# A change to a kernel

A Trainium2 kernel in Tile. Each change is traced through the code before it is run; then its result is given, and at the end why.

## The inputs

The reference program's inputs, by name, type and shape:

~~~text
L0_attn_hidden_states: float32 [8, 512, 256]
L0_attn_attention_mask: float32 [4, 256]
L0_attn_rel_embeddings: float32 [128, 256]
L0_attn_Wq: float32 [256, 256]
L0_attn_bq: float32 [256]
L0_attn_Wk: float32 [256, 256]
L0_attn_bk: float32 [256]
L0_attn_Wv: float32 [256, 256]
L0_attn_bv: float32 [256]
L0_attn_Wo: float32 [256, 256]
L0_attn_bo: float32 [256]
L0_attn_ln_scale: float32 [256]
L0_attn_ln_bias: float32 [256]
L0_ffn_W1: float32 [1024, 256]
L0_ffn_b1: float32 [1024]
L0_ffn_W2: float32 [256, 1024]
L0_ffn_b2: float32 [256]
L0_ffn_scale: float32 []
L1_attn_Wqkv: float32 [768, 256]
L1_attn_bqkv: float32 [768]
L1_attn_Wproj: float32 [256, 256]
L1_attn_bproj: float32 [256]
L1_ffn_router_weight: float32 [32, 256]
L1_ffn_router_bias: float32 [32]
L1_ffn_gate_w: float32 [32, 128, 256]
L1_ffn_up_w: float32 [32, 128, 256]
L1_ffn_down_w: float32 [32, 256, 128]
L1_ffn_shared_gate_w: float32 [256, 256]
L1_ffn_shared_up_w: float32 [256, 256]
L1_ffn_shared_down_w: float32 [256, 256]
~~~

## The kernel

This version passes the check below. Parts that the changes do not touch are left out, as marked.

~~~python
from collections import deque
from contextlib import ExitStack
from functools import partial
from itertools import cycle
import numpy as np
import concourse.bass as bass
import concourse.tile as tile
from concourse import mybir
from concourse._compat import with_exitstack
from concourse.masks import make_identity
F32 = mybir.dt.float32
I32 = mybir.dt.int32
# ... lines 13 to 16 left out
PSUM = bass.MemoryType.PSUM
DRAM = bass.MemoryType.DRAM
P = 128
B, S, H = 8, 512, 256
NT = S // P
# ... lines 22 to 102 left out
NE = 32
TOPK = 4
ROUTE_SCALE = 2.5
LOW = -3.0e38
NTOK = B * S
NB = B * NT
NS = NTOK * TOPK // P + NE
# ... lines 110 to 129 left out
        on = self.pattern[self.n % len(self.pattern)]
# ... lines 131 to 135 left out
def _transpose_rows(nc, psum, evac, outT, tiles, ident):
    n = len(tiles)
    for k in range(NK):
        pt = psum.tile([P, S], F32, tag="misc", name="pt")
        for i, t in enumerate(tiles):
            nc.tensor.transpose(pt[:, i * P : (i + 1) * P], t[:, k * P : (k + 1) * P], ident)
        evac(outT[:, k, :], pt[:, : n * P])
def _l0_attention(nc, tc, a, x, ident, mhalf, carry, prefetch):
    with ExitStack() as ctx:
# ... lines 145 to 149 left out
        ps_t = pool("a_pst", 2, space=PSUM)
# ... lines 151 to 164 left out
        def misc(name):
            if now < 0:
                return ps_t.tile([P, S], F32, tag="pst", name=name)
            return ps_m.tile([P, S], F32, tag="misc", name=name)
        def busy(n, w):
            idle = misc("idle")
            for _ in range(n):
                nc.tensor.matmul(idle, w[:, :P], w[:, :S], start=True, stop=True)
        def turn(b, k):
            pt = misc("pt")
            for t in range(NT):
                nc.tensor.transpose(pt[:, t * P : (t + 1) * P], xns[b % 3][:, t, k * P : (k + 1) * P], ident)
# ... lines 177 to 199 left out
        def projection(b, g):
            pqs = {}
            def half(w, n, scale, part):
                if part == 0:
# ... lines 204 to 215 left out
                for m in (n, n + 1):
                    nc.scalar.activation(sm[b, g][m], pqs[n], AF.Identity, bias=bias[:, m, g : g + 1], scale=scale)
            return [partial(half, wq, 0, -SCALE), partial(half, wk, 2, 1.0)]
        first = projection(0, 0)
        with tc.tile_pool(name="a_pos", bufs=1) as pp:
# ... lines 221 to 267 left out
            def products():
                for (w, name), e0 in (((wq, "bq"), HD), ((wk, "bk"), HD + 2)):
                    for n, f in enumerate(ends):
                        e = e0 + n
                        for part in (w[:, 0], w[:, 1], b_rows[name]):
                            prod = pp.tile([P, NH, HD], F32, tag="prod", name="prod", bufs=4)
                            nc.gpsimd.tensor_tensor(prod, part[:, :, :HD], f, ALU.mult)
                            nc.vector.tensor_reduce(
                                part[:, :, e : e + 1].rearrange("p h e -> p (h e)"), prod, AX.X, ALU.add
# ... lines 277 to 279 left out
            def bias_columns(n, name, e):
# ... lines 281 to 283 left out
                for g in range(NG):
                    c = NG * n + g
                    nc.tensor.matmul(
                        pb[:, c : c + 1],
                        row[:, 4 * g : 4 * g + 4, :].rearrange("p h e -> p (h e)"),
                        ident[:, 0:1],
# ... lines 290 to 292 left out
            with tc.manual_schedule():
# ... lines 294 to 321 left out
                for _ in range(3):
# ... lines 323 to 329 left out
                for _ in some:
# ... lines 331 to 347 left out
        steps = [(b, g, i, p) for b in range(B) for g in range(NG) for i in range(NT) for p in range(2)]
        wins, totals = {}, {}
        reads, adds = [], []
        cns = {b: [] for b in range(B)}
# ... lines 352 to 407 left out
        def products(n):
# ... lines 409 to 412 left out
            def part(side_, c0, c1):
# ... lines 414 to 418 left out
            parts = [partial(part, side_, c0, c1) for side_, c0, c1 in ((0, 0, cut), (1, cut, S)) if c0 < c1]
            return scs, parts
        def near_keys(n, j, sc):
            i = steps[n][2]
            lo, hi, c0, c1 = near(i)
            for m in range(lo, hi):
                nc.tensor.matmul(
                    sc[:, m * P : (m + 1) * P],
                    wins[n + 2 * (m - i)][1][:, j, (i - m + 1) * P : (i - m + 2) * P],
                    ident,
# ... lines 429 to 433 left out
        def weights(n, j, sc):
# ... lines 435 to 440 left out
            nc.scalar.activation(e, e, AF.Exp, bias=low, scale=-1.0, accum_out=totals[b, g // 2][:, i, r : r + 1])
            return e
        def turned(es):
            banks = [ps_t.tile([P, S], F32, tag="pst", name="et_ps") for _ in range(2)]
            for j, e in enumerate(es):
                for m in range(NT):
                    for f, bank in enumerate(banks):
                        rs, c = slice(64 * f, 64 * f + 64), (j * NT + m) * 64
                        nc.tensor.transpose(bank[:, c : c + 64], e[rs, m * P : (m + 1) * P], ident[rs, rs])
# ... lines 450 to 453 left out
        def weigh(n, ets, part):
            b, g, i, _ = steps[n]
            odd = g % 2 == 1
            for m in range(2 * part, 2 * part + 2):
# ... lines 458 to 466 left out
            if part == 0 or i < NT - 1 or not odd:
# ... lines 468 to 477 left out
        def divide(b, c, wide):
            spread = ps_m.tile([P, S], F32, tag="misc", name="spread")
            for i in range(NT):
                nc.tensor.transpose(spread[:, i * P : (i + 1) * P], wide[:, i, :], ident)
            nc.vector.tensor_tensor(c, c, spread, ALU.mult)
            cns[b].append(c)
        def finish(b):
            xn = xns[b % 3]
            stats = []
            def out(t, bank, pool):
                po = bank("po")
                for g in range(NC):
                    nc.tensor.matmul(
                        po[:, :H], cns[b][g][:, t * P : (t + 1) * P], wo[:, g, :], start=g == 0, stop=g == NC - 1
                    )
                nc.vector.tensor_tensor(xn[:, t, :], xn[:, t, :], po[:, :H], ALU.add)
# ... lines 494 to 503 left out
        plan, quotients = {}, {b: deque() for b in range(B)}
# ... lines 505 to 507 left out
        for b in range(B):
# ... lines 509 to 513 left out
            if b + 1 == B:
                rest.extend(done)
                continue
# ... lines 517 to 521 left out
        with tc.manual_schedule():
# ... lines 523 to 531 left out
            for now in range(len(steps) + 3):
# ... lines 533 to 557 left out
                if n % 2 and len(ets) >= 4:
                    four = [ets.popleft() for _ in range(4)]
# ... lines 560 to 570 left out
class _FFN:
    def __init__(self, nc, tc, a, x, ident, mhalf, carry, dram, rows):
        self.nc, self.tc, self.a, self.x, self.ident, self.mhalf = nc, tc, a, x, ident, mhalf
# ... lines 574 to 577 left out
        self.scale = carry.tile([P, 1], F32, tag="scale", name="scale")
        self.token_rows = [dram.tile([16, H], F32, tag=f"token_rows{n}", name=f"token_rows{n}") for n in range(2)]
        self.xn, self.xnT, self.stats, self.w = {}, {}, {}, {}
    def constants(self, *_):
# ... lines 582 to 584 left out
        nc.sync.dma_start(self.scale, a["lora_scale"].partition_broadcast(P))
    def load(self, *_):
# ... lines 587 to 589 left out
    def load2(self, *_):
# ... lines 591 to 615 left out
    def even_rows(self, b, half, pool, tag):
        even = pool.tile([P, 4, H], F32, tag=tag, name="even")
        rows = self.token_rows[b % 2].rearrange("(i two) c -> two i c", two=2)[0]
        self.nc.sync.dma_start(even, rows[4 * half : 4 * half + 4].partition_broadcast(P))
        return even
    def spread_first(self, *_):
# ... lines 622 to 627 left out
    def turn(self, b, k, bank, pool):
# ... lines 629 to 633 left out
        for t in range(NT):
            nc.tensor.transpose(pt[:, t * P : (t + 1) * P], self.xn[b][:, t, k * P : (k + 1) * P], self.ident)
        self.evac(xnT[:, k, :], pt)
        if k == NK - 1:
            self.odd = self.carry.tile([P, NK, 8], F32, tag="odd", name="odd", bufs=2)
            nc.vector.tensor_scalar(self.odd, xnT[:, :, 2:17:2], self.scale, None, ALU.mult)
# ... lines 640 to 658 left out
    def run(self, rest, after):
        nc, tc, x, rows = self.nc, self.tc, self.x, self.rows
        with ExitStack() as ctx:
# ... lines 662 to 679 left out
            def output(b, t):
                po = ps_o.tile([P, S], F32, tag="pso", name="po")
                for f in range(NF):
                    nc.tensor.matmul(
                        po[:, :H], hT[:, f, t * P : (t + 1) * P], self.w[b][2][:, f, :], start=f == 0, stop=f == NF - 1
                    )
                nc.vector.tensor_tensor(x[b][:, t, :], x[b][:, t, :], po[:, :H], ALU.add)
            def fill(n):
                part = slice(n * NS // B, (n + 1) * NS // B)
                to = rows.rearrange("(s p) c -> p s c", p=P)[:, part]
                filled.append(nc.sync.dma_start(to, empty.unsqueeze(1).to_broadcast([P, NS // B, ROW])))
# ... lines 691 to 697 left out
            with tc.manual_schedule():
# ... lines 699 to 703 left out
                for b in range(B):
                    hT = sb.tile([P, NF, S], F32, tag="hT", name="hT")
                    for f in range(NF):
# ... lines 707 to 712 left out
                        if b == B - 1:
# ... lines 714 to 721 left out
                            continue
# ... lines 723 to 728 left out
                        elif f == 7 and b == B - 2:
# ... lines 730 to 732 left out
                    for t in range(NT):
                        output(b, t)
                        if b + 1 < B:
# ... lines 736 to 739 left out
def _halves(x, u):
    h, p = divmod(u, B // 2)
    return [x[2 * p + r][:, 2 * h + t, :] for r in range(2) for t in range(2)]
class _L1Inputs:
# ... lines 744 to 758 left out
    def measure(self, u):
        self.stats[u] = _batch_norm_stats(self.nc, self.wp, _halves(self.x, u), 1e-5, self.mhalf)
# ... lines 761 to 765 left out
    def norm(self, u):
        rstd, shift = self.stats.pop(u)
        xl = self.xl[u] = self.wp.tile([P, NT, H], F32, tag="xl", name="xl")
        for t, rows in enumerate(_halves(self.x, u)):
            self.nc.scalar.activation(
                xl[:, t, :], rows, AF.Identity, bias=shift[:, t : t + 1], scale=rstd[:, t : t + 1]
            )
def _l1(nc, tc, a, x, out, ident, mhalf, rows, results, filled, inputs, early):
    U = B
    seen = lambda u: 4 if u % 4 < 2 else 8
    with ExitStack() as ctx:
        pool = lambda name, bufs, **kw: ctx.enter_context(tc.tile_pool(name=name, bufs=bufs, **kw))
        routing, attention, banks = ExitStack(), ExitStack(), ExitStack()
        wp = routing.enter_context(tc.tile_pool(name="m_w", bufs=1, side="right"))
# ... lines 780 to 784 left out
        ps_o = banks.enter_context(tc.tile_pool(name="m_pso", bufs=1, space=PSUM))
        vec = nc.vector
        shares = early.tile([P, NB, TOPK], F32, tag="shares", name="shares")
# ... lines 788 to 809 left out
        rb, before, earlier, pages, through = (
            consts[n] for n in ("router_bias", "before", "earlier", "pages", "through")
        )
        dest = wp.tile([P, NB, TOPK], I32, tag="dest", name="dest")
# ... lines 814 to 819 left out
        pay = wp.tile([P, NT, TOPK, ROW], F32, tag="pay", name="pay")
# ... lines 821 to 823 left out
        room = wp.tile([NE, U + 1], F32, tag="room", name="room")
        nc.gpsimd.memset(room, 0.0)
# ... lines 826 to 833 left out
        def scatter(group, to, index, source, last):
            ins = nc.gpsimd.indirect_dma_start(
                to, bass.IndirectOffsetOnAxis(ap=index, axis=0), source, None, bounds_check=last
# ... lines 837 to 845 left out
        waiting = deque()
        def busy(n):
            idle = quick("idle")
            for _ in range(n):
# ... lines 850 to 855 left out
        prods, sums, sc, softs, values, turned = {}, {}, {}, {}, {}, {}
# ... lines 857 to 864 left out
        def turn1(u, c):
# ... lines 866 to 868 left out
            for t in range(NT):
                nc.tensor.transpose(pt[:, t * P : (t + 1) * P], inputs.xl[u][:, t, c * P : (c + 1) * P], ident)
# ... lines 871 to 898 left out
        def multiplied(u, m):
            n, r = of_row(u, m)
            p = prods[u, m] = ap.tile([P, NK, 2, S // 2], F32, tag="prod", name="prod", bufs=5)
            two = lambda w: w.rearrange("p c (r s) -> p c r s", r=2)
            vec.tensor_tensor(
                p, two(q[u]), two(k[n])[:, :, r, :].unsqueeze(2).to_broadcast([P, NK, 2, S // 2]), ALU.mult
            )
        def summed(u, g):
# ... lines 907 to 917 left out
            sums[u, g] = ap.tile([P, S], F32, tag="sum", name="sum")
            nc.scalar.copy(sums[u, g], ps)
        def scored(u, g):
# ... lines 921 to 923 left out
            for t in range(NT):
                nc.tensor.transpose(pt[:, t * P : (t + 1) * P], sums[u, g][:, t * P : (t + 1) * P], ident)
# ... lines 926 to 929 left out
        def softmax1(u):
# ... lines 931 to 934 left out
            nc.scalar.activation(s, s, AF.Exp, scale=HD**-0.5)
# ... lines 936 to 951 left out
        def gathered(u, m):
            if m == 0:
                turned[u] = [ps_o.tile([P, S], F32, tag=f"pso{c}", name=f"ao{c}") for c in range(NK)]
            w, last = values.pop((u, m)), m == seen(u) - 1
            for c, ps in enumerate(turned[u]):
                for t in range(NT):
                    nc.tensor.matmul(
                        ps[:, t * P : (t + 1) * P],
                        w[:, t, c * P : (c + 1) * P],
                        ident,
                        start=m == 0 and t == 0,
                        stop=last,
# ... lines 964 to 966 left out
            if last:
# ... lines 968 to 974 left out
        def biased(u):
            for r in range(2):
                two = two_tiles(u, r)
                vec.tensor_tensor(two, two, inputs.bproj.unsqueeze(1).to_broadcast([P, 2, H]), ALU.add)
        def projected(u, r):
            po = slow("po")
            for j in range(2):
                t = 2 * r + j
                for c in range(NK):
                    nc.tensor.matmul(
                        po[:, j * H : (j + 1) * H],
# ... lines 986 to 990 left out
            two = two_tiles(u, r).rearrange("p t c -> p (t c)")
            vec.tensor_tensor(two, two, po, ALU.add)
        xn, xT, stats, hids, chosen, scores_of, mores, tabs, ranked, tops = {}, {}, {}, {}, {}, {}, {}, {}, {}, {}
        def measure2(u):
            stats[u] = _batch_norm_stats(nc, sb, _halves(x, u), 1e-5, mhalf)
        def norm2(u):
# ... lines 997 to 1000 left out
            for t, part in enumerate(_halves(x, u)):
                if u + 1 == U and t % 2:
                    _normalize(vec, xn[u][:, t, :], part, mv, rstd, t)
                    continue
                nc.scalar.activation(
                    xn[u][:, t, :], part, AF.Identity, bias=shift[:, t : t + 1], scale=rstd[:, t : t + 1]
# ... lines 1007 to 1009 left out
        def turn2(u):
            xT[u] = (sb if u + 1 < U else keep).tile([P, NK, S], F32, tag="xT", name="xT", bufs=1)
            for c in range(NK):
                pt = quick("pt2")
                for t in range(NT):
                    nc.tensor.transpose(pt[:, t * P : (t + 1) * P], xn[u][:, t, c * P : (c + 1) * P], ident)
# ... lines 1016 to 1033 left out
        def route(u):
# ... lines 1035 to 1046 left out
            same = sb.tile([P, NT, 4, 4], F32, tag="same", name="same", bufs=1)
# ... lines 1048 to 1072 left out
            vec.memset(top[:, :, TOPK:], LOW)
# ... lines 1074 to 1087 left out
        def count(u):
# ... lines 1089 to 1094 left out
            vec.tensor_copy(room[:, u + 1 : u + 2], whole)
            more = sb.tile([NE, 1], F32, tag="more", name="more")
            vec.tensor_tensor(more, room[:, u + 1 : u + 2], room[:, u : u + 1], ALU.subtract)
            mores[u] = more
        def take(u):
# ... lines 1100 to 1102 left out
            nc.tensor.matmul(base, ones[:NE, :NE], room[:, u : u + 1], start=False, stop=True)
            yield
            tab = sb.tile([NE, 4], F32, tag="tab", name="tab")
            vec.tensor_tensor(tab[:, 0:1], base, room[:, u : u + 1], ALU.subtract)
            vec.tensor_copy(tab[:, 1:2], room[:, u : u + 1])
# ... lines 1108 to 1121 left out
        def send(u):
# ... lines 1123 to 1126 left out
            if u + 1 < U:
                for i in range(4):
                    nc.tensor.matmul(
                        by[:, i, :], tab[:, i : i + 1].to_broadcast([NE, P]), ident[:NE, :NE], start=True, stop=True
                    )
            else:
                own = sb.tile([NE, 4, NE], F32, tag="own", name="own", bufs=1)
                vec.tensor_tensor(
                    own,
                    ident[:NE, :NE].unsqueeze(1).to_broadcast([NE, 4, NE]),
# ... lines 1137 to 1154 left out
            slot = sb.tile([P, NT, TOPK], I32, tag="slot", name="slot")
            vec.tensor_scalar(slot, top[:, :, :TOPK], 1.0, None, ALU.subtract)
            for i in range(TOPK):
# ... lines 1158 to 1163 left out
            eq = sb.tile([P, NT, TOPK, NE], F32, tag="eq", name="eq", bufs=1)
            vec.tensor_tensor(
                eq,
                key.unsqueeze(2).to_broadcast([P, NT, TOPK, NE]),
                top[:, :, :TOPK].unsqueeze(3).to_broadcast([P, NT, TOPK, NE]),
                ALU.is_equal,
            )
            vec.tensor_tensor(eq, eq, w.unsqueeze(2).to_broadcast([P, NT, TOPK, NE]), ALU.mult)
            weight = sb.tile([P, NT, TOPK], F32, tag="weight", name="weight", bufs=1)
            vec.tensor_reduce(weight, eq, AX.X, ALU.add)
            vec.scalar_tensor_tensor(
                shares[:, NT * u : NT * u + NT, :], weight, ROUTE_SCALE, share.unsqueeze(2).to_broadcast([P, NT, TOPK]),
                ALU.mult, ALU.mult,
            )
        def hidden(u, half):
            gate, up, _ = shared[half]
# ... lines 1180 to 1193 left out
        def add_shared(u, r):
            po = slow("pos")
            for j in range(2):
                t = 2 * r + j
                for i in range(2):
                    nc.tensor.matmul(
                        po[:, j * H : (j + 1) * H],
# ... lines 1201 to 1206 left out
            two = two_tiles(u, r).rearrange("p t c -> p (t c)")
            vec.tensor_tensor(two, two, po, ALU.add)
        def experts():
            far = sb.tile([P, 2, B * NE], F32, tag="eq", name="far", bufs=1)
            vec.tensor_tensor(
                far,
                pages.unsqueeze(2).to_broadcast([P, 2, B * NE]),
                bounds.rearrange("p b e -> p (b e)").unsqueeze(1).to_broadcast([P, 2, B * NE]),
# ... lines 1215 to 1219 left out
            for c, width in enumerate((P, NS - P)):
                nc.tensor.matmul(
                    ps[:, c * P : c * P + width],
                    index[:, c : c + 1].to_broadcast([P, P]),
                    ident[:, :width],
# ... lines 1225 to 1230 left out
        def doubts():
            top = tops[U - 1]
            inside = sb.tile([P, 2, NT * TOPK], F32, tag="inside", name="inside", bufs=1)
            for i, limit in enumerate((AHEAD_OF, AHEAD_OF + NAHEAD)):
                vec.tensor_scalar(
                    inside[:, i, :].rearrange("p (t k) -> p t k", k=TOPK), top[:, :, :TOPK], float(P * limit), None, ALU.is_gt
# ... lines 1237 to 1250 left out
        def pace():
            for _ in range(min(2, len(waiting))):
# ... lines 1253 to 1266 left out
        def do(word):
            name, _, of = word.partition(":")
# ... lines 1269 to 1277 left out
                do(word)
        attention.close()
        keep = pool("m_keep", 1)
        store = keep.tile([P, NE, 3 * H], F32, tag="store", name="store")
        for e in range(0, NE, 4):
            nc.sync.dma_start(store[:, e : e + 4, :], a["experts"][e : e + 4].rearrange("e p c -> p e c"))
        number = keep.tile([P, NS], I32, tag="number", name="number")
        used = keep.tile([P, 2], I32, tag="used", name="used")
        with tc.manual_schedule():
            for word in ORDER[1].split():
                do(word)
        banks.close()
        ps_r = pool("m_psr", 2, space=PSUM)
        ps_t = pool("m_pst", 2, space=PSUM)
        ps_e = pool("m_pse", 2, space=PSUM)
        ps_y = pool("m_psy", 2, space=PSUM)
        def lent(width, *tiles):
            flat = [t.rearrange("p a c -> p (a c)") if len(t.shape) == 3 else t for t in tiles]
            return cycle([f[:, c : c + width] for f in flat for c in range(0, f.shape[1] - width + 1, width)])
        lends = {
            "r": lent(ROW, inputs.xl[U - 1], xn[U - 1]),
            "rT": lent(H, xT[U - 1]),
            "acte": lent(P, acts),
            "hide": cycle([inputs.xl[U - 1][:, NT - 1, P:], xn[U - 1][:, NT - 1, P:]]),
            "hidT": lent(P, inputs.bproj),
            "y": lent(H, inputs.wqkv, inputs.wproj),
        }
        sizes = {"r": (ROW, TILES + 3), "rT": (H, 3), "acte": (P, 3), "hide": (P, 3), "hidT": (P, 3), "y": (H, 8)}
        tp = None
        def room(name):
            if tp is None:
                return next(lends[name])
            width, bufs = sizes[name]
            return tp.tile([P, width], F32, tag=name, name=name, bufs=bufs)
        def fetch(s, sent=None):
            r = room("r")
            ins = nc.sync.dma_start(r, rows[s * P : (s + 1) * P, :])
            if sent:
                tc.declare_no_dep(ins.ins, group="rows", keep=[o.ins for o in sent], reason="later rows go to other pages")
                after(ins, sent)
            else:
                after(ins, scattered["rows"][-16:])
            return r
        def numbers(s):
            _, found = nc.values_load_multi_w_load_instructions(
                number[0:1, s : s + 8],
                [mybir.EngineType.PE],
                min_val=0,
                max_val=NE - 1,
                skip_runtime_bounds_check_because="all but the bits of an expert's number are masked out",
            )
            return dict(enumerate(found, s))
        def spread(r):
            pt = ps_r.tile([P, S], F32, tag="psr", name="ptr")
            for k in range(NK):
                nc.tensor.transpose(pt[:, k * P : (k + 1) * P], r[:, k * P : (k + 1) * P], ident)
            rT = room("rT")
            nc.vector.tensor_copy(rT, pt[:, :H])
            return rT
        def expert_hidden(w, rT):
            pg = ps_e.tile([P, S], F32, tag="pse", name="pge")
            for k in range(NK):
                nc.tensor.matmul(
                    pg[:, :H], rT[:, k * P : (k + 1) * P], w[:, k * H : (k + 1) * H], start=k == 0, stop=k == NK - 1
                )
            act = room("acte")
            nc.scalar.activation(act, pg[:, :P], AF.Silu)
            hid = room("hide")
            nc.vector.tensor_tensor(hid, act, pg[:, P : 2 * P], ALU.mult)
            return hid
        def turned_hidden(hid):
            pt = ps_t.tile([P, S], F32, tag="pst", name="pth")
            nc.tensor.transpose(pt[:, :P], hid, ident)
            hidT = room("hidT")
            nc.vector.tensor_copy(hidT, pt[:, :P])
            return hidT
        def result(w, to, hid):
            po = ps_y.tile([P, S], F32, tag="psy", name="poe")
            nc.tensor.matmul(po[:, :H], hid, w[:, 2 * H :], start=True, stop=True)
            y = room("y")
# ... lines 1358 to 1367 stand in the diff
            )
            if sent:
                tc.declare_no_dep(
                    ins.ins, group="results", keep=[o.ins for o in sent], reason="later rows are none of its"
                )
                tc.add_to_no_dep_group("gathers", ins.ins)
# ... lines 1374 to 1380 stand in the diff
                to, w[:, part, :], shares[:, NT * u + t, part : part + 1], to if part else x_t, ALU.mult, ALU.add
            )
        def put(u, t, queue=nc.sync):
            h, p = divmod(u, 4)
            to = out.rearrange("b (t p) c -> b p t c", p=P)
            if isinstance(t, tuple):
                (r,) = t
# ... lines 1388 to 1403 stand in the diff
        def pages_of(order, each=lambda q: None, sent=None):
            n, tiles, rTs, made, hidTs, to = len(order), {}, {}, {}, {}, {}
            lead = min(TILES if tp else 6, n)
            for q in range(lead):
                tiles[q] = fetch(order[q], sent)
            for q in range(-3, n):
                if 0 <= q < n - lead:
                    tiles[q + lead] = fetch(order[q + lead], sent)
                if q + 3 < n:
                    rTs[q + 3] = spread(tiles[q + 3])
                    to[q + 3] = tiles[q + 3][:, H : H + 1]
                    if sent:
                        nc.vector.tensor_copy(aims[:, q + 3 : q + 4].bitcast(I32), to[q + 3].bitcast(I32))
                        to[q + 3] = aims[:, q + 3 : q + 4]
                if 0 <= q + 2 < n:
                    if order[q + 2] % 8 == 0:
                        which.update(numbers(order[q + 2]))
                    made[q + 2] = expert_hidden(weights(order[q + 2]), rTs.pop(q + 2))
                if 0 <= q + 1 < n:
                    hidTs[q + 1] = turned_hidden(made.pop(q + 1))
                if q >= 0:
                    result(weights(order[q]), to.pop(q), hidTs.pop(q))
                    each(q)
        first_pages = list(range(AHEAD_OF, AHEAD_OF + NAHEAD))
        others = [s for s in range(SURE) if s not in first_pages]
        finished = [0]
        def between(q):
            for f in beside.pop(q, []):
                f()
            reached = (others[q + 1] if q + 1 < len(others) else SURE) - 1
            while finished[0] < B - 1 and NE + S * TOPK // P * finished[0] - 1 <= reached:
                finish(finished[0], q, finished[0] == B - 2)
                finished[0] += 1
        def rest(s):
            with tc.If(filled_rows > s * P):
                with tc.manual_schedule():
                    pages_of(range(s, s + 8))
                if s + 8 < NS:
                    rest(s + 8)
        _, (filled_rows, unready) = nc.values_load_multi_w_load_instructions(
            used[0:1, 0:2],
            [
                mybir.EngineType.PE,
                mybir.EngineType.DVE,
                mybir.EngineType.Activation,
                mybir.EngineType.Pool,
                mybir.EngineType.SP,
            ],
            min_val=0,
            max_val=NS * P,
            skip_runtime_bounds_check_because="the rows of the pages in use",
        )
        def summed_up(u, t):
            for part in range(TOPK):
                add(u, t, part)
            put(u, t, nc.scalar)
        with tc.manual_schedule():
            pages_of(first_pages, sent=scattered["rows"][-32:-16])
        routing.close()
        tp = pool("m_t", 2)
        with tc.manual_schedule():
            pages_of(others, between)
            for s in sorted(beside):
                for f in beside[s]:
                    f()
        with tc.If(unready > 0):
            with tc.manual_schedule():
# ... lines 1471 to 1486 stand in the diff
    keep = ctx.enter_context(tc.tile_pool(name="keep", bufs=1))
    x = []
    for b in range(B):
        x.append(keep.tile([P, NT, H], F32, tag=f"x{b}", name=f"x{b}"))
    nc.scalar.dma_start(x[0], a["x"][0].rearrange("(t p) c -> p t c", p=P))
    ident = keep.tile([P, P], F32, tag="ident", name="ident")
    make_identity(nc, ident)
    mhalf = keep.tile([P, 8], F32, tag="mhalf", name="mhalf")
    nc.gpsimd.memset(mhalf, -0.5)
    dram = ctx.enter_context(tc.tile_pool(name="sorted", bufs=1, space=DRAM))
    rows = dram.tile([NS * P, ROW], F32, tag="rows", name="rows")
    results = dram.tile([(NTOK * TOPK + NS * P), H], F32, tag="results", name="results")
    with ExitStack() as carried:
        carry = carried.enter_context(tc.tile_pool(name="carry", bufs=1))
        ffn = _FFN(nc, tc, a, x, ident, mhalf, carry, dram, rows)
        rest = _l0_attention(nc, tc, a, x, ident, mhalf, carry, ffn.prefetch())
        with tc.tile_pool(name="early", bufs=1, side="right") as early:
            inputs = _L1Inputs(nc, tc, a, x, mhalf, early)
            filled = ffn.run(rest, inputs)
            carried.close()
            _l1(nc, tc, a, x, out, ident, mhalf, rows, results, filled, inputs, early)
def _buckets(r):
    d = np.abs(r)
    d = np.where(d < 32, 31, d)
    far = np.ceil(np.log(d / 32) / np.log(127 / 32) * 31 - 1e-6) + 32
    return np.where(d <= 32, d, far * np.sign(r)).astype(np.int64)
def _constants():
    onehot = np.zeros((2, P, W), np.float32)
    j = np.arange(W - 1)
    for t, r in enumerate((127 - j, j - 127)):
        place = 64 - _buckets(-r) if t else 64 + _buckets(r)
        onehot[t, np.clip(place, 0, 127), j] += 1.0
        onehot[t, np.where(r > 0, 127, 0), j] -= 1.0
    m = np.arange(P)
    tail = np.zeros((P, 2), np.float32)
    for e, t, value in ((HD, 0, 1.0), (HD + 1, 0, -1.0), (HD + 2, 1, -SCALE), (HD + 3, 1, SCALE)):
        tail[m % 32 == e, t] = value
    i = np.arange(4)
    heads = np.zeros((P, NK, 32), np.float32)
    for k in range(NK):
        heads[m, k, NH // NK * k + m // HD] = 1.0
    tiles = np.arange(NB).reshape(B // 2, 2, 2, 2).transpose(2, 0, 1, 3).reshape(NB)
    before = (i[None, :] < i[:, None]).astype(np.float32).reshape(16)
    return {
        "onehot": onehot,
        "tail": tail,
        "later": np.tril(np.ones((P, P), np.float32), -1),
        "before": before,
        "heads": heads,
        "through": (P * np.minimum(NE + S * TOPK // P * np.arange(B), SURE)).astype(np.float32),
        "pages": (P * (m[:, None] + P * np.arange(2))).astype(np.float32),
        "earlier": np.triu(np.ones((P, P), np.float32), 1),
        "dest": (
            (P * tiles[None, :, None] + m[:, None, None]) * TOPK + np.arange(TOPK)
        ).astype(np.int32),
        "spare": (NTOK * TOPK + P * np.arange(NS)[None, :] + m[:, None]).astype(np.int32),
    }
def _spread(w):
    out = np.zeros((*w.shape[:-1], NH, 32), w.dtype)
    out[..., :HD] = w.reshape(*w.shape[:-1], NH, HD)
    return out.reshape(*w.shape[:-1], NH * 32)
def _odd_last(w):
    return w.reshape(-1, NC, 2, H // NG).transpose(0, 2, 1, 3).reshape(w.shape)
def _experts(gate, up, down):
    first = np.concatenate([gate, up], axis=1).transpose(0, 2, 1).reshape(NE, NK, P, H).transpose(0, 2, 1, 3)
    return np.concatenate([first.reshape(NE, P, NK * H), down.transpose(0, 2, 1)], axis=2)
def _layout(v):
    return {
        "x": v["L0_attn_hidden_states"],
        "wq_pad": _spread(v["L0_attn_Wq"]),
        "wk_pad": _spread(v["L0_attn_Wk"]),
        "wv": _odd_last(v["L0_attn_Wv"]),
        "wo_rows": v["L0_attn_Wo"].reshape(NC, 2, 4, HD, H).transpose(0, 2, 1, 3, 4).reshape(H, H),
        "bq_pad": _spread(v["L0_attn_bq"]),
        "bk_pad": _spread(v["L0_attn_bk"]),
        "bv": _odd_last(v["L0_attn_bv"]),
        "bo": v["L0_attn_bo"],
        "ln_scale": v["L0_attn_ln_scale"],
        "ln_bias": v["L0_attn_ln_bias"],
        "relT": v["L0_attn_rel_embeddings"].T,
# ... lines 1567 to 1583 left out
def kernel(**inputs):
# ... lines 1585 to 1592 left out
    out = nc.dram_tensor("out", (B, S, H), F32, kind="ExternalOutput").ap()
# ... lines 1594 to 1597 left out
~~~

## The check

Each version is built for the chip and then run in the instruction-level simulator with its race detector on. The run must end, and the outputs must be finite and agree with the reference within bounds. A version can fail by a data race, a semaphore race, a deadlock, NaN or inf, wrong values, a read of memory that it has not written, or a refusal by the build. The simulator fills memory that was never written with NaN and refuses most reads of bytes that still belong to an earlier tile. Tile gives a tile its slot at its first write; tiles of one tag take their slots in the order in which the code first writes them, while other ready work may be reordered; a deadlock over slots is found when the kernel is built. The race detector takes semaphore waits and drains, with what follows from them, as order. Queue order serves between TensorE's matmuls and transposes, except in the row-tile case below; on another engine it does not order a compute instruction's write after an earlier compute instruction's read, whatever the distance. It also counts as data races, when nothing orders them, two engines on one PSUM bank and 32-partition quadrant, reads included; two matmuls from different row tiles of one tiling mode into one bank and quadrant; and two Pool instructions in which different Q7 cores both read or both write the same 16 partitions, the cores being counted from each operand's start partition. A wait on an engine's compute instruction covers its earlier compute instructions. Most reads of SBUF or PSUM bytes last written under another tensor's name are refused, padding included.

## Change 1, to the kernel above

~~~diff
--- before.py
+++ after.py
@@ -1358,10 +1358,11 @@
             nc.scalar.copy(y, po[:, :H])
             scatter("results", results, to.bitcast(U32), y, NTOK * TOPK + NS * P - 1)
         z, sums_of = {}, {}
-        def gather(u, t, sent):
+        def gather(u, t, sent, again=False):
             h, p = divmod(u, 4)
             i = NT * (2 * p + t // 2) + 2 * h + t % 2
-            z[u, t] = tp.tile([P, TOPK, H], F32, tag="z", name="z", bufs=5)
+            if not again:
+                z[u, t] = tp.tile([P, TOPK, H], F32, tag="z", name="z", bufs=5)
             ins = nc.sync.dma_start(
                 z[u, t].rearrange("p k c -> p (k c)"),
                 results[i * P * TOPK : (i + 1) * P * TOPK, :].rearrange("(p k) c -> p (k c)", k=TOPK),
@@ -1374,7 +1375,7 @@
                 after(ins, sent)
         def add(u, t, part):
             w, x_t = z[u, t], _halves(x, u)[t]
-            if t == 0 and part == 0:
+            if u not in sums_of:
                 sums_of[u] = tp.tile([P, NT, H], F32, tag="sums", name="sums", bufs=3)
             to = sums_of[u][:, t, :]
             nc.vector.scalar_tensor_tensor(
@@ -1388,16 +1389,18 @@
                 nc.sync.dma_start(to[2 * p + r, :, 2 * h : 2 * h + 2, :], sums_of[u][:, 2 * r : 2 * r + 2, :])
             else:
                 queue.dma_start(to[2 * p + t // 2, :, 2 * h + t % 2, :], sums_of[u][:, t, :])
-        beside = {}
+        beside, held_back = {}, [(B - 2, t) for t in (2, 3)]
         def finish(b, q, last):
             sent = scattered["results"][-16:]
             for t in range(NT):
                 beside.setdefault(q + 2 + t if last else q + 3 + 3 * t, []).append(partial(gather, b, t, sent))
+                if (b, t) in held_back:
+                    continue
                 for part in range(TOPK):
                     beside.setdefault(q + 5 + 2 * t + part // 2 if last else q + 8 + 3 * t + part, []).append(
                         partial(add, b, t, part)
                     )
-            for r in range(2):
+            for r in range(1 if last else 2):
                 beside.setdefault(q + 9 + 4 * r if last else q + 22 + r, []).append(partial(put, b, (r,)))
         weights = lambda s: store[:, bass.ds(which[s], 1), :].rearrange("p e c -> p (e c)")
         which = {}
@@ -1471,16 +1474,49 @@
                 pages_of(first_pages)
             rest(SURE)
             with tc.manual_schedule():
+                again = tp.tile([P, NT, H], F32, tag="sums", name="sums", bufs=3)
                 for u in range(B - 1):
+                    first_sums, sums_of[u] = sums_of[u], again
                     for t in range(NT):
-                        gather(u, t, None)
-                    for t in range(NT):
-                        summed_up(u, t)
+                        if (u, t) in held_back:
+                            gather(u, t, None, again=True)
+                        else:
+                            gather(u, t, None)
+                            summed_up(u, t)
+                    sums_of[u] = first_sums
         with tc.manual_schedule():
-            for t in range(NT):
-                gather(B - 1, t, None)
-            for t in range(NT):
-                summed_up(B - 1, t)
+            last = B - 1
+            scaled = {}
+            for t in (2, 3):
+                for pair in range(2):
+                    two = x[0][:, 2 * (t - 2) + pair, :]
+                    for j in range(2):
+                        d = scaled[t, 2 * pair + j] = two[:, j * P : (j + 1) * P]
+                        nc.scalar.activation(
+                            d, ident, AF.Copy, scale=shares[:, NT * last + t, 2 * pair + j : 2 * pair + j + 1]
+                        )
+            warm_up = ps_t.tile([P, S], F32, tag="pst", name="warm_up")
+            for _ in range(26):
+                nc.tensor.matmul(warm_up[:, :H], ident, store[:, 0, :H], start=True, stop=True)
+            for t in (2, 0, 3):
+                gather(last, t, None)
+            summed_up(*held_back[0])
+            gather(last, 1, None)
+            summed_up(*held_back[1])
+            po = ps_y.tile([P, S], F32, tag="psy", name="pol")
+            for t in (2, 3):
+                for k in range(TOPK):
+                    nc.tensor.matmul(
+                        po[:, (t - 2) * H : (t - 1) * H], scaled[t, k], z[last, t][:, k, :],
+                        start=k == 0, stop=k == TOPK - 1,
+                    )
+            for t in (0, 1):
+                summed_up(last, t)
+            for t in (2, 3):
+                nc.vector.tensor_tensor(
+                    sums_of[last][:, t, :], po[:, (t - 2) * H : (t - 1) * H], _halves(x, last)[t], ALU.add
+                )
+            put(last, (1,))
 @with_exitstack
 def decoder_kernel(ctx: ExitStack, tc: tile.TileContext, a: dict, out: bass.AP):
     nc = tc.nc
~~~

### Trace

1. The hunks, in order.
- `gather` gains `again`. With it set, no new tile of tag "z" (`bufs=5`, [P, 4, 256]) is made and the DMA rewrites the existing `z[u, t]`.
- `add` allocates `sums_of[u]` (tag "sums", `bufs=3`) when `u not in sums_of`.
- `finish`: `held_back = [(6, 2), (6, 3)]` are gathered but not added. With `last`, only `put(6, (0,))` is queued.
- Inside `tc.If(unready > 0)`: one "sums" tile `again` serves u = 0..6, and held-back tiles are regathered in place.
- Tail: `scaled` written into `x[0]` by ScalarE, 26 matmuls into a "pst" tile, reordered gathers, a "psy" tile `po`, two VectorE adds and `put(7, (1,))`.

2. "z" slots, five in all. `finish` is called with `last` only for b = 6 (`finished[0] == B - 2`). After the `beside` work, z[6,0] and z[6,1] have had their adds. z[6,2] and z[6,3] stay live until `summed_up(*held_back[..])` in the tail, which leaves three free.
- Inside the If, each `gather(u, t, None)` is followed at once by `summed_up(u, t)`, so one more slot is enough.
- At u = 6 there, t = 0 and 1 rebind `z[6,0]` and `z[6,1]`, which the tail never reads. t = 2 and 3 write tiles made outside the If, valid whether the branch runs or not.
- Tail: gathers (7,2), (7,0), (7,3) bring the count to 5. `summed_up(6,2)` needs only z[6,2], `shares`, x and `sums_of[6]`, so it frees a slot. `gather(7,1)` takes it.

The count peaks at 5 of 5 and no gather waits on a later instruction.

3. "sums" slots, three in all. In the main pass, the first add for each u is (t=0, part=0), at index q+8 or q+5, so the new condition allocates at the same point. `sums_of[6]` stays live across the If and `again` is the second tile. `sums_of[u] = first_sums` restores the names. In the tail, 7 is not in `sums_of`, so `add(7, 0, 0)` allocates it. At most three are live.

Reuse of `again[:, t, :]` for u+1 is a write after the `put` DMA's read of the same tile, which Tile tracks from the access history.

4. Is every row of `out` written, from written sums?
- u = 6 gives h = 1, p = 2. `put(6, (0,))` stores `sums_of[6][:, 0:2]` at index q+9. Its adds sit at q+5..q+6 (t=0) and q+7..q+8 (t=1), both earlier.
- t = 2 and 3 of u = 6 are added in the tail. Part 0 reads `x_t`, not `to`, so unwritten sums are not read. `put(u, t, nc.scalar)` stores them.
- u = 7: t = 0 and 1 go out through `summed_up`. t = 2 and 3 are written by `tensor_tensor` and stored by `put(7, (1,))` as `sums_of[7][:, 2:4]` to batch 2·3+1 = 7, tiles 2:4. `_halves(x, 7)[2]` is `x[7][:, 2, :]`, which agrees.

Coverage is complete.

5. Does `scaled` destroy live x? `x[0]` is [P, 4, 256]. t=2 uses tiles 0 and 1, t=3 uses tiles 2 and 3, each cut into two 128-column halves, which gives eight distinct blocks. `_halves(x, u)` reads `x[0]` only for p = 0, that is u = 0 and u = 4. Their adds are all traced before the tail, in `beside` or in the If. The tail reads x for u = 6 (`x[5]`) and u = 7 (`x[6]`, `x[7]`). The write is under the name `x0` and is read back under it, so no later reader is harmed.

6. The activation itself: `AF.Copy` with `scale=shares[:, 28 + t, k:k+1]`, a [P,1] fp32 SBUF pointer, and no bias. The Trainium skill, "ScalarE: Activation LUTs", states that scale and bias may be per-partition pointer operands applied before the function. The result is diag(shares). `shares[:, 28:32]` is written by the `scalar_tensor_tensor` for u = 7, and the passing tail reads the same columns through `add`. The operands are legal as printed.

7. The warm-up. `warm_up` is a full "pst" bank, with lhsT `ident` [128,128] and rhs `store[:, 0, :H]` [128,256], loaded by the `e = 0` DMA. Each matmul has start and stop set. Nothing reads the tile, and its release depends only on those matmuls. The slot's earlier tile was released after its `tensor_copy`. No other engine touches this bank.

8. Two groups in the bank of `po`. t=2 writes columns 0:256 and t=3 writes 256:512. Does the second `start=True` spoil the first? The Trainium skill, "PSUM — Partial Sum Buffer", states that `first_mm` clears the written-bits over the whole bank but leaves the data, and that matmuls complete in program order.
- The loop order is t outer, k inner. (2,0) starts and (2,1)..(2,3) accumulate.
- (3,0) then clears the bits after group 2 is finished, and its data stays readable.
- (3,1)..(3,3) add onto columns that (3,0) set.
- The warning there is about groups open at once. The section is under `tc.manual_schedule()`, and the groups are traced one after the other on a single engine.

The value is `diag(s).T @ z[7,t][:, k, :]`, which is s·z per token. Summed over k and added to x, it equals the four `add` calls up to rounding order. The zero entries of the diagonal multiply gathered rows that are real results, the same rows `add` consumed before, so no NaN enters.

9. The final adds. Each has one PSUM input and one SBUF input, which is legal on VectorE. Both are traced after all eight matmuls, and Tile orders same-bank pairs of two engines within a tensor, so the t=2 read does not overlap group 3's writes. `sums_of[7]` exists by then, because `summed_up(7, 0)` precedes.

10. Regathering into a live tile. `gather(6, 2, None, again=True)` is a write after the first DMA's write on the same tile, across the entry of the If, which is scheduled as a discrete unit. With `sent=None`, no dependency is dropped. The tail reads of z[6,2] follow the end of the If. The test that decides whether the branch is taken is partly left out, and both paths leave z[6,2] and z[6,3] written.

11. Weighing. No fault follows from the printed lines. The tightest place is the "z" tag at 5 of 5, closed by `summed_up(*held_back[0])` standing before `gather(last, 1, None)`. The riskiest new access is the overwrite of `x[0]`, closed by `_halves(x, u)` pointing the tail at `x[5]`..`x[7]`. The remaining doubt lies in how the build treats tiles held across the If and the pointer scale on `AF.Copy`. The version is expected to pass.

Verdict before the run: it passes the check (chance of passing: 72 in 100).

### Result

The version passed the check. It also gave the right result on a Trainium2 chip.

## Why change 1 passed

A near version deadlocked:

~~~text
DeadlockException: Deadlock detected!
Tile sums_27901 (needed by I-27013, BassTileConditionalBlock from kernel.py::1472) is waiting for a slot of tag 'sums' (without tag= or offset=, a tile's tag is its name) of pool 'm_t' (bufs=3); only 1 of that tag's slots is held (by sums_26962), but this control-flow block can't start until as many are free as its body uses.
If the tiles on a line above must be live at the same time, raise bufs= for their tag or give some of them another tag.
  line 1629, in kernel: with tile.TileContext(nc) as tc:
~~~

From that version to this one:

~~~diff
--- before.py
+++ after.py
@@ -1376,5 +1376,5 @@
         def add(u, t, part):
             w, x_t = z[u, t], _halves(x, u)[t]
-            if t == 0 and part == 0:
+            if u not in sums_of:
                 sums_of[u] = tp.tile([P, NT, H], F32, tag="sums", name="sums", bufs=3)
             to = sums_of[u][:, t, :]
@@ -1475,6 +1475,7 @@
             rest(SURE)
             with tc.manual_schedule():
+                again = tp.tile([P, NT, H], F32, tag="sums", name="sums", bufs=3)
                 for u in range(B - 1):
-                    first_sums = sums_of[u]
+                    first_sums, sums_of[u] = sums_of[u], again
                     for t in range(NT):
                         if (u, t) in held_back:
@@ -1489,5 +1490,5 @@
             for t in (2, 3):
                 for pair in range(2):
-                    two = room("r")
+                    two = x[0][:, 2 * (t - 2) + pair, :]
                     for j in range(2):
                         d = scaled[t, 2 * pair + j] = two[:, j * P : (j + 1) * P]
~~~

The deciding rule comes from the message: a control-flow block "can't start until as many are free as its body uses". Tag "sums" has `bufs=3`.

This change keeps `sums_of[6]` live across `tc.If(unready > 0)`, because the `held_back` tiles (6,2) and (6,3) are added only in the tail. That tile is likely the holder sums_26962, and it leaves two slots free.

In the near version, `if t == 0 and part == 0:` makes a new "sums" tile for each u = 0..6 inside the body, seven in all. Two free slots were not enough, so the block asked for all three. It waited for a tile that is released only by the tail, which follows the block.

Here the body makes one tile, `again`. `first_sums, sums_of[u] = sums_of[u], again` points every add at it, and `if u not in sums_of:` stops `add` from allocating more. One slot is needed and two are free.

The kernel before the change had the same allocating line inside the block. It was protected by `finish`, which added and stored all four tiles of u = 6 beforehand, so no "sums" tile was held.

The third differing line, `two = room("r")`, stands in the tail and takes tag "r", which the message does not name. None of the differences was run alone.

The trace in hindsight. Step 3 decided it, by counting `sums_of[6]` and `again` across the block, but it counted live tiles and never stated the block-entry rule. Step 2's "one more slot is enough" rests on the same guess. Tag "z" passed with two of five slots held and 26 new tiles in the body, and how the build counts that is not printed. Step 11 ranked "z" tightest, while the near run broke on "sums". No run shows whether the branch was taken. The result settles both open doubts: the build accepts these held tiles, and the pointer scale on `AF.Copy` gave right values on the chip.

To carry over. When a change keeps a tile live across a `tc.If` block, check the slots of that tag free at the block's entry against what the body uses. How the build counts that use is not printed: seven new "sums" tiles did not fit two free slots, while 26 new "z" tiles passed with three free. With at least one slot of the tag free at the block's entry, a body that makes one tile of the tag and reuses it is the safe form.
